# A change to a kernel

A Trainium2 kernel in raw Bass. Each change is traced through the code before it is run; then its result is given, and at the end why.

## The inputs

From the reference program:

~~~python
kernel_name = 'mk_prb_d4_jaxref_r8_e42a52'
~~~

The reference program's inputs, by name, type and shape:

~~~text
L0_attn_x: float32 [4, 512, 256]
L0_attn_A: float32 [256, 64]
L0_attn_B: float32 [256, 64]
L0_attn_C_w: float32 [256, 256]
L0_attn_C_b: float32 [256]
L0_attn_D_w: float32 [256, 256]
L0_attn_D_b: float32 [256]
L0_attn_log_delta: float32 [256]
L0_ffn_in_gamma: float32 [256]
L0_ffn_in_beta: float32 [256]
L0_ffn_agg_w: float32 [256, 256]
L0_ffn_agg_b: float32 [256]
L0_ffn_pn_gamma: float32 [256]
L0_ffn_pn_beta: float32 [256]
L0_ffn_d1_w: float32 [256, 1024]
L0_ffn_d1_b: float32 [1024]
L0_ffn_d2_w: float32 [1024, 256]
L0_ffn_d2_b: float32 [256]
L0_ffn_bc_w: float32 [256, 256]
L0_ffn_bc_b: float32 [256]
L0_ffn_gate_w: float32 [256, 256]
L0_ffn_gate_b: float32 [256]
L0_ffn_out_gamma: float32 [256]
L0_ffn_out_beta: float32 [256]
L1_ffn_gate_w: float32 [32, 256]
L1_ffn_gate_b: float32 [32]
L1_ffn_w_gate: float32 [32, 256, 128]
L1_ffn_b_gate: float32 [32, 128]
L1_ffn_w_up: float32 [32, 256, 128]
L1_ffn_b_up: float32 [32, 128]
L1_ffn_w_down: float32 [32, 128, 256]
L1_ffn_b_down: float32 [32, 256]
L2_attn_Wq: float32 [256, 1024]
L2_attn_Wk: float32 [256, 1024]
L2_attn_Wv: float32 [256, 2048]
L2_attn_Wg: float32 [256, 2048]
L2_attn_Ws: float32 [256, 1024]
L2_attn_Wo: float32 [2048, 256]
L2_attn_g_norm_weight: float32 [128]
L2_ffn_ln1_w: float32 [256]
L2_ffn_ln2_w: float32 [256]
L2_ffn_kv_d_w: float32 [256, 64]
L2_ffn_q_d_w: float32 [256, 64]
L2_ffn_k_u_w: float32 [64, 128]
L2_ffn_v_u_w: float32 [64, 256]
L2_ffn_q_u_w: float32 [64, 128]
L2_ffn_rope_k_w: float32 [256, 128]
L2_ffn_rope_q_w: float32 [64, 128]
L2_ffn_o_w: float32 [256, 256]
L2_ffn_sh_gate: float32 [256, 128]
L2_ffn_sh_up: float32 [256, 128]
L2_ffn_sh_down: float32 [128, 256]
L2_ffn_r_gate: float32 [7, 256, 128]
L2_ffn_r_up: float32 [7, 256, 128]
L2_ffn_r_down: float32 [7, 128, 256]
L2_ffn_router_w: float32 [256, 7]
L2_ffn_router_b: float32 [7]
L3_attn_qkv: float32 [256, 768]
L3_attn_o_proj: float32 [256, 256]
L3_attn_gamma: float32 [256]
L3_attn_beta: float32 [256]
L3_ffn_gate_w: float32 [256, 8]
L3_ffn_w0: float32 [8, 256, 512]
L3_ffn_w1: float32 [8, 256, 512]
L3_ffn_wo: float32 [8, 512, 256]
L3_ffn_decoder_segment_ids: int32 [4, 256]
L3_ffn_decoder_positions: int32 [4, 256]
~~~

## The kernel

This version passes the check below. Parts that the changes do not touch are left out, as marked.

~~~python
from contextlib import ExitStack
import numpy as np
import concourse.bass as bass
from concourse import mybir
F32 = mybir.dt.float32
ALU = mybir.AluOpType
ACT = mybir.ActivationFunctionType
AX = mybir.AxisListType
P = 128
ROW = 260
B, T, D = 4, 512, 256
TOK = B * T
# ... lines 13 to 27 left out
class Steps:
    def __init__(self, eng, sem, base=0, total=None):
        self.eng, self.sem, self.base, self.total, self.n = eng, sem, base, total, 0
    def __call__(self, instruction):
        instruction.then_inc(self.sem, 1)
        self.n += 1
        self.eng.wait_ge(self.sem, self.base + self.n)
    def close(self):
        assert self.total is None or self.n == self.total, self.n
def wait_apart(eng, sem, value, waited):
    eng.wait_ge(sem, value)
    eng.sem_inc(waited, 1)
# ... lines 40 to 42 left out
    def sem(self, name):
        handle = self.nc.alloc_semaphore(name=f"{self.name}_{name}")
        self.keep.append(handle)
        return handle
# ... lines 47 to 69 left out
def in_chunks(w):
    if len(w.shape) == 1:
        return w.rearrange("(c p) -> p c", p=P)
    return w.rearrange("(c p) n -> p c n", p=P)
def on_all_partitions(row, n):
    return row.unsqueeze(0).to_broadcast([n] + list(row.shape))
def token_rows(x, p):
# ... lines 77 to 96 stand in the diff
    do(eng.tensor_tensor(var[:], me, mo, ALU.subtract))
    do(eng.tensor_tensor(var[:], var[:], var[:], ALU.mult))
    do(eng.scalar_tensor_tensor(out=var[:], in0=raw[:, :, 2], scalar=4.0 / D, in1=var[:],
                                op0=ALU.mult, op1=ALU.add))
    do(eng.scalar_tensor_tensor(out=var[:], in0=raw[:, :, 5], scalar=4.0 / D, in1=var[:],
                                op0=ALU.mult, op1=ALU.add))
    if rms:
        do(eng.tensor_tensor(raw[:, :, 0], mean[:], mean[:], ALU.mult))
        do(eng.tensor_tensor(var[:], var[:], raw[:, :, 0], ALU.add))
    do(eng.tensor_scalar(mean[:], mean[:], 0.5, None, ALU.mult))
    do(eng.tensor_scalar(var[:], var[:], 0.25, eps, ALU.mult, ALU.add))
class Normalise:
    BANKS = 4
    def __init__(self, st, core, src, tok_out, out_T, eps, rms=False, gain=None, shift=None, also_load=None, ring=4,
                 turned=None, parts=2, row=None, banks=None):
        self.core, self.src, self.tok_out, self.out_T, self.eps, self.rms = core, src, tok_out, out_T, eps, rms
        self.gain, self.shift, self.also_load, self.ring, self.parts = gain, shift, also_load, ring, parts
        self.PER = TILES // parts
        self.raw = st.sb("raw", [P, TILES, 6])
        self.mean, self.var, self.rstd = (st.sb(n, [P, TILES]) for n in ("mean", "var", "rstd"))
        if tok_out is None and row is None:
# ... lines 118 to 120 left out
        if banks is None:
            self.turned = st.ps("turned", [P, self.BANKS, 512]) if turned is None else turned
# ... lines 123 to 129 left out
        self.n_gain = (gain is not None) + (shift is not None)
        self.do = None
    def row_of(self, t):
        return self.tok_out[:, t, :] if self.tok_out is not None else self.row[t % self.ring]
    def bank(self, t):
        return self.banks[t % len(self.banks)]
    def of(self, part):
        return range(part * self.PER, (part + 1) * self.PER)
    def sync(self, sp):
        for k, w in enumerate((self.gain, self.shift)):
            if w is not None:
                sp.dma_start(self.gs[:, k, :], in_chunks(w), allow_slow_non_contiguous=True).then_inc(self.gain_in, 16)
        if self.also_load is not None:
            self.also_load(sp)
    def part_stats(self, dve, part):
        raw, tiles = self.raw, slice(part * self.PER, (part + 1) * self.PER)
        if self.do is None:
            self.do = Steps(dve, self.dve_step)
        do = self.do
        for t in self.of(part):
            dve.bn_stats(raw[:, t, :], self.src[:, t, :]).then_inc(self.stats, 1)
        dve.wait_ge(self.stats, (part + 1) * self.PER)
        me, mo, m, x = raw[:, tiles, 1], raw[:, tiles, 4], self.mean[:, tiles], self.var[:, tiles]
        if self.rms:
            do(dve.tensor_tensor(raw[:, tiles, 0], me, me, ALU.mult))
            do(dve.tensor_tensor(raw[:, tiles, 3], mo, mo, ALU.mult))
            do(dve.tensor_tensor(x, raw[:, tiles, 0], raw[:, tiles, 3], ALU.add))
            do(dve.tensor_scalar(x, x, 2.0, None, ALU.mult))
        else:
            do(dve.tensor_tensor(x, me, mo, ALU.subtract))
            do(dve.tensor_tensor(x, x, x, ALU.mult))
        do(dve.scalar_tensor_tensor(out=x, in0=raw[:, tiles, 2], scalar=4.0 / D, in1=x, op0=ALU.mult, op1=ALU.add))
        do(dve.scalar_tensor_tensor(out=x, in0=raw[:, tiles, 5], scalar=4.0 / D, in1=x, op0=ALU.mult, op1=ALU.add))
        dve.tensor_scalar(x, x, 0.25, self.eps, ALU.mult, ALU.add).then_inc(self.var_ready, 1)
        if not self.rms:
            do(dve.tensor_tensor(m, me, mo, ALU.add))
            dve.tensor_scalar(m, m, 0.5, None, ALU.mult).then_inc(self.mean_ready, 1)
    def tile_row(self, dve, t):
# ... lines 168 to 171 left out
        if self.tok_out is None and t >= self.ring:
# ... lines 173 to 179 left out
    def part_rows(self, dve, part):
        for t in self.of(part):
            self.tile_row(dve, t)
    def vector(self, dve):
        for part in range(self.parts):
            self.part_stats(dve, part)
        for part in range(self.parts):
            self.part_rows(dve, part)
    def part_power(self, pool, part):
        tiles = slice(part * self.PER, (part + 1) * self.PER)
        pool.wait_ge(self.var_ready, part + 1)
        pool.tensor_tensor(self.rstd[:, tiles], self.var[:, tiles], self.core.consts[:, C_HALF:C_HALF + self.PER],
                           ALU.pow).then_inc(self.rstd_ready, 1)
    def gpsimd(self, pool):
        for part in range(self.parts):
            self.part_power(pool, part)
# ... lines 196 to 202 left out
    def tensor(self, pe, behind=None):
        for t in range(TILES):
            self.tile_turn(pe, t)
            if behind is not None and t >= 2:
                pe.wait_ge(self.rows_taken, t - 1)
                behind(t - 2)
        if behind is not None:
            for t in range(TILES - 2, TILES):
                pe.wait_ge(self.rows_taken, t + 1)
                behind(t)
    def tile_out(self, act, t):
        act.wait_ge(self.rows_turned, t + 1)
        out, turned = col_group(self.out_T, t // 2, t % 2), self.bank(t)[:, 0:D]
# ... lines 216 to 218 left out
        for c in range(DC):
            if self.shift is not None:
# ... lines 221 to 225 left out
    def scalar(self, act):
        act.preload_act_table(ACT.Identity)
        if self.n_gain:
            act.wait_ge(self.gain_in, 16 * self.n_gain)
        for t in range(TILES):
            self.tile_out(act, t)
class NormaliseSplit(Normalise):
    BEHIND, AT = 3, 8
    def __init__(self, st, core, src, tok_out, dst, eps, w):
        Normalise.__init__(self, st, core, src, tok_out, None, eps, also_load=w.load_first)
        self.dst, self.w, self.hi_out = dst, w, st.sem("hi_out")
    def vector(self, dve):
        for part in range(self.parts):
            self.part_stats(dve, part)
# ... lines 240 to 248 left out
    def gpsimd(self, pool):
        Normalise.gpsimd(self, pool)
        w = self.w
        pool.wait_ge(w.hi_ready, B)
        pool.tensor_tensor(w.parts.lo[:, 0, :], w.raw[:, 0, :], w.parts.hi[:, 0, :].bitcast(F32), ALU.subtract
                           ).then_inc(w.split, B)
    def scalar(self, act):
        w = self.w
        for t in range(TILES):
            if t == self.AT:
                act.wait_ge(w.arrived[0], 96)
                act.activation(w.parts.hi[:, 0, :], w.raw[:, 0, :], ACT.Copy).then_inc(w.hi_ready, B)
            act.wait_ge(self.rows_turned, t + 1)
            act.activation(col_group(self.dst.hi, t // 2, t % 2),
                           self.bank(t)[:, 0:D].rearrange("p (c q) -> p c q", c=DC), ACT.Copy).then_inc(self.hi_out, 1)
def normalise(nc, st, core, *args, **kw):
    in_stage(nc, Normalise(st, core, *args, **kw))
# ... lines 266 to 274 left out
class MixWeights:
    HIDDEN = 1024
    def __init__(self, st, dram):
        self.dram, HC = dram, self.HIDDEN // P
# ... lines 279 to 285 left out
    def load(self, sp):
        dram = self.dram
# ... lines 288 to 303 left out
def layer0_mix(nc, st, core, w, gsT, gateT, last_rows, also_store):
    sem = st.sem
# ... lines 306 to 322 left out
    FIRST, IN_STEP = 5, (1, 1, 1, 2)
# ... lines 324 to 326 left out
    with nc.Block() as block:
        @block.sync
        def _(sp):
            sp.dma_start(last_rows[:], core.xn[P - 1:P, 3::4, :]).then_inc(s["last_in"], 16)
            also_store(sp)
        @block.tensor
        def _(pe):
            def project(n):
                m, kind = n // 3, n % 3
                b, o = m // DC, m % DC
                here = core.xnT[:, :, b * T:(b + 1) * T]
# ... lines 338 to 363 left out
            for n in items(done, FIRST):
                project(n)
            done += FIRST
# ... lines 367 to 412 left out
        def _(act):
# ... lines 414 to 430 left out
            for n in items(done, FIRST):
                gates(n)
            done += FIRST
# ... lines 434 to 444 left out
        def _(pool):
            for n in range(KS + 1):
                pool.wait_ge(s["dve_step"], n * TSTEPS + 8)
                pool.tensor_tensor(rstd[:], var[:], core.consts[0:B, C_HALF:C_HALF + 1], ALU.pow
                                   ).then_inc(s["rstd_ready"], 1)
            pool.wait_ge(w.out_in, 32)
            for g in range(GROUPS):
                x = core.x[:, 2 * g:2 * g + 2, :]
                pool.tensor_tensor(x, x, w.out_norm[:, 1, :].unsqueeze(1).to_broadcast([P, 2, D]), ALU.add
                                   ).then_inc(s["x_shifted"], 1)
# ... lines 455 to 519 left out
def layer0_join(nc, st, core, w, gsT, gateT):
    sem = st.sem
    y, gain = core.xn, w.out_norm[:, 0, :]
# ... lines 523 to 532 left out
        def _(act):
            for c in range(DC):
                act.activation(diag[:, c, :], core.ident, ACT.Copy, scale=core.ab_sum[:, c:c + 1]
                               ).then_inc(s["diag_ready"], 1)
            for b in range(B):
                for c in range(DC):
                    act.activation(diag[:, DC * (b + 1) + c, :], core.ident, ACT.Copy, scale=core.bcT[:, c, b:b + 1]
                                   ).then_inc(s["diag_ready"], 1)
            for t in range(TILES):
                act.wait_ge(s["sums_back"], t + 1)
                if t >= SLOTS:
                    act.wait_ge(s["x_added"], t - SLOTS + 1)
                act.activation(row[:, t % SLOTS, :], sums[:, t % SLOTS, 0:D], ACT.Copy).then_inc(s["rows_copied"], 1)
        @block.tensor
        def _(pe):
            for t in range(TILES):
                b = t // TB
                pe.wait_ge(s["diag_ready"], DC * (b + 2))
                if t >= SLOTS:
                    pe.wait_ge(s["rows_copied"], t - SLOTS + 1)
                    pe.wait_ge(s["y_ready"], t - SLOTS + 1)
                for out, src, first, ready in ((sums, gsT, 0, s["sums_back"]), (ff, gateT, DC * (b + 1), s["ff_back"])):
                    for c in range(DC):
                        ins = pe.matmul(out[:, t % SLOTS, c * P:(c + 1) * P], col_group(src, t // 2, t % 2)[:, c, :],
                                        diag[:, first + c, :], start=True, stop=True)
                    ins.then_inc(ready, 1)
        @block.gpsimd
        def _(pool):
            for half in range(2):
                tiles = slice(half * HALF, (half + 1) * HALF)
                for t in range(half * HALF, (half + 1) * HALF):
                    pool.wait_ge(s["rows_copied"], t + 1)
                    pool.tensor_tensor(core.x[:, t, :], core.x[:, t, :], row[:, t % SLOTS, :], ALU.add
                                       ).then_inc(s["x_added"], 1)
                pool.wait_ge(s["var_ready"], half + 1)
                pool.tensor_tensor(rstd[:, tiles], var[:, tiles], core.consts[:, C_HALF:C_HALF + HALF], ALU.pow
                                   ).then_inc(s["rstd_ready"], 1)
# ... lines 570 to 605 left out
class Attention1:
    HD, H2, PAD = 16, 8, 32
    def __init__(self, st, core, slots, bank4):
        HD, H2, PAD = self.HD, self.H2, self.PAD
        self.core, self.slots = core, slots
        self.keys, self.e = st.sb("keys", [P, 2, DC, P]), st.sb("e", [P, 2, H2, P])
        self.vals, self.sums = st.sb("vals", [P, 2, H2, PAD]), st.sb("sums", [P, 2, DC, P])
        self.inv, self.part = st.sb("inv", [P, 2, H2]), st.sb("part", [P, 2, H2, HD])
# ... lines 614 to 621 left out
    def sync(self, sp):
        self.slots.load_rest(sp)
    def gpsimd(self, pool):
        pool.memset(self.vals[:], 1.0).then_inc(self.ones, 1)
# ... lines 626 to 664 left out
    def scalar(self, act):
        core, HD = self.core, self.HD
        def key_rows(g, p):
            act.activation(self.keys[:, p, :, :], col_group(core.xnT, g, p), ACT.Copy,
                           scale=core.consts[:, C_EVEN + p:C_EVEN + p + 1]).then_inc(self.keys_ready, 1)
        def value_rows(g, p):
            act.wait_ge(self.summed, 2 * g + p + 1)
            act.activation(self.vals[:, p, :, 0:HD],
                           self.own(core.xn[:, bass.ds(2 * g + p, 1), :].rearrange("q t d -> q (t d)"), p),
# ... lines 674 to 701 left out
    def vector(self, dve):
        core, HD, H2 = self.core, self.HD, self.H2
# ... lines 704 to 707 left out
        def finish(g, p):
# ... lines 709 to 713 left out
            dve.tensor_tensor(self.part[:, p, :, :], o[:, :, 0:HD],
# ... lines 715 to 718 left out
            dve.tensor_tensor(x, x, self.part[:, p, :, :], ALU.add).then_inc(self.tile_done, 1)
# ... lines 720 to 730 left out
class AbcWeights:
    WQ, WC = 3 * DC * P, 3 * DC * P + 2 * DC * 2 * P
    def __init__(self, st, dram, raw):
        self.dram, self.PV = dram, 2 * P
        self.raw, self.parts = raw, st.sb_parts("w", [P, 2, self.WC])
# ... lines 736 to 741 left out
    def load(self, sp, slot, hp):
# ... lines 743 to 752 left out
    def load_first(self, sp):
        for slot in range(2):
            self.load(sp, slot, slot)
def layer2_abc(nc, st, core, dram, a, w, aT, w2):
    sem = st.sem
# ... lines 758 to 762 left out
    w_raw, w_in_parts, w_o, w_qks, w_vg, load = w.raw, w.parts, w.o, w.qks, w.vg, w.load
# ... lines 764 to 774 left out
    on, gr = (st.sb(n, [P, 2, NCH, DV]) for n in ("on", "gr"))
# ... lines 776 to 782 left out
    names = ("once_in q_ready k_ready s_ready v_ready g_ready q_copied k_copied s_clipped e_ready "
             "c_ready r_ready v_copied tanh_ready gate_ready k_turned e_turned r_turned k_tok_ready e_tok_ready "
             "r_tok_ready scores_ready sm_ready hk_sums hk_step ok_ready hv_sums hv_step zeros logit_step ex_ready "
# ... lines 786 to 790 left out
    rn = Normalise(Stage(nc, st.keep, st.scope, "r2"), core, core.xn, None, aT, 1e-5, rms=True,
# ... lines 792 to 808 left out
    def rounds(eng, unit):
        for u in range(ROUNDS * PER):
            unit(u, u % PER, u == 0, u == ROUNDS * PER - 1)
    with nc.Block() as block:
        @block.sync
        def _(sp):
            sp.dma_start(gnorm[:], dram["L2_attn_g_norm_weight"].unsqueeze(1),
                         allow_slow_non_contiguous=True).then_inc(s["once_in"], 16)
            for i in range(1, ROUNDS):
                for slot in range(2):
                    sp.wait_ge(s["y_ready"], (i - 1) * PER + (slot + 1) * B)
                    load(sp, slot, i * 2 + slot)
            rn.sync(sp)
            sp.wait_ge(w_split, HP * B)
            w2.load(sp)
        @block.gpsimd
        def _(pool):
            pool.memset(hk[:], 0.0).then_inc(s["zeros"], 1)
# ... lines 827 to 852 left out
        def _(pe):
            pe.wait_ge(s["zeros"], 1)
# ... lines 855 to 977 left out
            def part(steps, u, k):
# ... lines 979 to 1084 left out
        def _(dve):
            dve.wait_ge(s["zeros"], 1)
# ... lines 1087 to 1201 left out
class Attention2Weights:
# ... lines 1203 to 1221 left out
    def load(self, sp):
        for dst, src in self.loads:
            sp.dma_start(dst, src).then_inc(self.loaded, 16)
def layer2_attention(nc, st, core, dram, aT, w):
    sem = st.sem
# ... lines 1227 to 1266 left out
        for pair in range(2):
# ... lines 1268 to 1299 left out
    with nc.Block() as block:
# ... lines 1301 to 1433 left out
        def _(sp):
            qn.sync(sp)
        @block.gpsimd
        def _(pool):
            pool.memset(v[:], 1.0).then_inc(s["zeros"], 1)
            pool.memset(nm[:], 0.0).then_inc(s["zeros"], 1)
            for n in range(4 * B):
                b, c, q = n // 4, n // 2 % 2, n % 2
                pool.wait_ge(s["rot_done"], n + 1)
                for p in range(2):
                    to = (keys, qm)[q][:, p, c, b * T:(b + 1) * T]
# ... lines 1445 to 1458 left out
            for b in range(B):
                wait_apart(pool, s["y_added"], b + 1, s["pool_waited"])
                x = core.x[:, 4 * b:4 * b + 4, :]
                pool.tensor_tensor(x, x, core.xn[:, 4 * b:4 * b + 4, :], ALU.add)
                qn.part_power(pool, b)
        @block.scalar
        def _(act):
# ... lines 1466 to 1469 left out
            act.wait_ge(s["zeros"], 1)
# ... lines 1471 to 1483 left out
            for g in range(G):
                for n, (pair, k) in enumerate(T_ORDER):
                    act.wait_ge(s["t_ready"], 6 * g + n + 1)
                    w = 2 * P if k == 2 else T
                    act.activation(probs[:, g % 2, 2 * pair:2 * pair + 2, T_AT[k]:T_AT[k] + w],
                                   slot["t", g, pair, k][:, :, 0:w], ACT.Exp).then_inc(s["exp_ready"], 1)
# ... lines 1490 to 1499 left out
        def _(dve):
# ... lines 1501 to 1515 left out
            dve.wait_ge(s["zeros"], 2)
# ... lines 1517 to 1521 left out
            for g in range(G):
# ... lines 1523 to 1525 left out
                for pair in range(2):
                    for i, (k, _) in enumerate(BESIDE):
                        n = 6 * g + 3 * pair + i
                        ps = slot["s", g, pair, k]
                        dve.wait_ge(s["s_ready"], n + 1)
                        if k == 0:
                            ins = dve.tensor_reduce(top[:, 2 * pair:2 * pair + 2, :],
                                                    ps.rearrange("q i (b k) -> q i b k", k=P), AX.X, ALU.max)
                        elif k == 1:
                            dve.tensor_reduce(past[:, 2 * pair:2 * pair + 2, 0], ps[:, :, 3 * P:4 * P], AX.X, ALU.max)
                            ins = dve.tensor_reduce(past[:, 2 * pair:2 * pair + 2, 2], ps[:, :, 0:3 * P], AX.X, ALU.max)
                        else:
                            ins = dve.tensor_reduce(past[:, 2 * pair:2 * pair + 2, 1], ps[:, :, 0:2 * P], AX.X, ALU.max)
# ... lines 1539 to 1559 left out
            for b in range(B + 2):
                if b < B:
                    normalise_heads(b)
                if b >= 2:
                    dve.wait_ge(s["y_ready"], b - 1)
                    xn = core.xn[:, 4 * (b - 2):4 * (b - 2) + 4, :]
                    dve.tensor_tensor(xn, slot["y", b - 2].rearrange("q i (k d) -> q (i k) d", d=D), xn, ALU.add
                                      ).then_inc(s["y_added"], 1)
                if b >= 3:
                    dve.wait_ge(s["y_added"], b - 2)
                    qn.part_stats(dve, b - 3)
                if b >= 4:
                    qn.part_rows(dve, b - 4)
            dve.wait_ge(s["y_added"], B)
            qn.part_stats(dve, B - 1)
            for part in (B - 2, B - 1):
                qn.part_rows(dve, part)
# ... lines 1577 to 1601 left out
def route(nc, st, core, spec, aT, cw, a, first_loads, first_hi, first_lo):
    sem = st.sem
    a_hi = sem("a_hi")
    R, K = spec.routed, spec.top
# ... lines 1606 to 1609 left out
    which = st.scope.enter_context(nc.sbuf_tensor(st.name + "_which", [P, TILES, 8], mybir.dt.uint32))
# ... lines 1611 to 1615 left out
    n_in = 16 * (1 + (spec.router_bias is not None))
    if spec.down_b is not None:
# ... lines 1618 to 1622 left out
    with nc.Block() as block:
        @block.sync
        def _(sp):
            sp.dma_start(w[:], in_chunks(spec.router)).then_inc(w_in, 16)
            if spec.router_bias is not None:
                sp.dma_start(bias[:], on_all_partitions(spec.router_bias, P)).then_inc(w_in, 16)
            if spec.down_b is not None:
                sp.dma_start(db[:], spec.down_b).then_inc(w_in, 16)
            first_loads(sp)
        @block.tensor
        def _(pe):
# ... lines 1634 to 1639 left out
            if spec.down_b is not None:
# ... lines 1641 to 1656 left out
        def _(pool):
            pool.wait_ge(a_hi, 1)
            pool.tensor_tensor(a.lo[:], aT[:], a.hi[:].bitcast(F32), ALU.subtract)
            first_lo(pool)
        @block.scalar
        def _(act):
            act.activation(a.hi[:], aT[:], ACT.Copy).then_inc(a_hi, 1)
            if spec.weigh == "sigmoid":
                act.wait_ge(step, 2)
                act.activation(scores[:, :, 0:R], scores[:, :, 0:R], ACT.Sigmoid).then_inc(act_done, 1)
            else:
                act.wait_ge(step, 2)
                act.activation(weight[:], weight[:], ACT.Exp).then_inc(act_done, 1)
            first_hi(act)
        @block.vector
        def _(dve):
# ... lines 1673 to 1677 left out
            if spec.router_bias is not None:
# ... lines 1679 to 1706 left out
            for k in range(K):
                to = cw[:, :, 0:R] if k == 0 else hit[:]
                do(dve.tensor_tensor(to, numbers, which[:, :, k:k + 1].to_broadcast([P, TILES, R]), ALU.is_equal))
                do(dve.tensor_tensor(to, to, weight[:, :, k:k + 1].to_broadcast([P, TILES, R]), ALU.mult))
                if k:
                    do(dve.tensor_tensor(cw[:, :, 0:R], cw[:, :, 0:R], hit[:], ALU.add))
            if spec.down_b is not None:
# ... lines 1714 to 1723 left out
def experts(nc, st, core, spec, aT):
    sem = st.sem
    E = spec.experts
    I = spec.gate.shape[2]
# ... lines 1728 to 1735 left out
    RING = 4
# ... lines 1737 to 1757 left out
    def load(sp, u, e):
# ... lines 1759 to 1762 left out
    def first_loads(sp):
        for u in range(U):
            load(sp, u, u)
# ... lines 1766 to 1784 left out
    py = st.ps("py", [P, 2, 4, D])
# ... lines 1786 to 1799 left out
    def rounds(eng, body):
        body(0, True, False)
        if ROUNDS > 2:
            with eng.Fori(1, ROUNDS - 1) as i:
                body(i, False, False)
        body(ROUNDS - 1, False, True)
    with nc.Block() as block:
        @block.sync
        def _(sp):
            def body(i, first, last):
                for u in range(U):
                    if not last:
                        sp.wait_ge(w_split, PIECES * U * i + PIECES * (u + 1))
                        load(sp, u, (i + 1) * U + u)
            rounds(sp, body)
# ... lines 1815 to 1887 left out
        def _(pool):
            def body(i, first, last):
                for k in range(STEPS):
                    if swiglu:
                        wait_apart(pool, u_taken, i * STEPS + k + 3, pool_waited)
                        pool.tensor_scalar(up[:, k % 2, :], up[:, k % 2, :], spec.limit, -spec.limit, ALU.min,
                                           ALU.max).then_inc(up_clipped, 1)
                    if piece_after(k) and not (last and k // PER == U - 1):
                        u, p = piece_after(k)
                        rest_of_weights(pool, u, p, i * U * PIECES + (k // PER + 1) * PIECES + p + 1)
            rounds(pool, body)
# ... lines 1899 to 1953 left out
class Slots:
    def __init__(self, nc, st, layer, spec):
        self.spec = spec
        self.E, self.K, self.I = spec.routed, spec.top, spec.gate.shape[2]
# ... lines 1958 to 1960 left out
        self.xs = nc.dram_tensor(layer + "_slots_in", [rows, ROW], F32).ap()
        self.ys = nc.dram_tensor(layer + "_pairs_out", [PAIR_ROWS + self.K * TOK, D], F32).ap()
        self.cleared, self.scattered, self.loaded = st.sem("cleared"), st.sem("scattered"), st.sem("loaded")
        self.router_in, self.ROUTER = st.sem("router_in"), 16 * (1 + (spec.router_bias is not None))
        self.CLEARS = 4
    def clear(self, sp, zeros):
        n = self.blocks // (2 * self.CLEARS)
        for k in range(self.CLEARS):
            to = self.xs[k * n * 2 * P:(k + 1) * n * 2 * P, :].rearrange("(n q i) d -> q n (i d)", q=P, i=2)
            sp.dma_start(to, zeros[:].unsqueeze(1).to_broadcast([P, n, 2 * ROW])).then_inc(self.cleared, 16)
    def place_pairs(self, st):
        u32 = mybir.dt.uint32
        self.weight = st.sb("weight", [P, TILES, self.K])
        self.cw = st.sb("cw", [P, TILES, self.E]) if self.spec.down_b is not None else None
# ... lines 1975 to 1979 left out
        self.router_b = st.sb("router_b", [P, self.E]) if self.spec.router_bias is not None else None
    def load_router(self, sp):
        sp.dma_start(self.router[:], in_chunks(self.spec.router)).then_inc(self.router_in, 16)
        if self.router_b is not None:
            sp.dma_start(self.router_b[:], on_all_partitions(self.spec.router_bias, P)).then_inc(self.router_in, 16)
    def scatter(self, pool, core, first, end):
        for n in range(first, end):
            k, t = n // TILES, n % TILES
            pool.indirect_dma_start(self.xs[:, :], bass.IndirectOffsetOnAxis(ap=self.row_of[:, k, t:t + 1], axis=0),
# ... lines 1989 to 2005 left out
        E, I = self.E, self.I
# ... lines 2007 to 2030 left out
class Slots3(Slots):
# ... lines 2032 to 2039 left out
    def load(self, sp):
        self.load_router(sp)
        for to, src, chunks in ((self.gate, self.spec.gate, DC), (self.up, self.spec.up, DC),
                                (self.down, self.spec.down, self.MC)):
            for c in range(chunks):
                sp.dma_start(to[:].rearrange("p e (c n) -> p e c n", c=chunks)[:, :, c, :],
                             src[:, c * P:(c + 1) * P, :].rearrange("e p n -> p e n")).then_inc(self.loaded, 16)
def slots_route(nc, st, core, r, aT, norm, beside=None, then=None):
    sem = st.sem
    spec, E, K, NB = r.spec, r.E, r.K, r.blocks
    biased, w, router_b = r.router_b is not None, r.router, r.router_b
    taken = 0
    def scratch(name, n):
        nonlocal taken
        if then is None:
# ... lines 2055 to 2058 left out
    which = st.scope.enter_context(nc.sbuf_tensor(st.name + "_which", [P, TILES, 8], mybir.dt.uint32))
# ... lines 2060 to 2078 left out
    with nc.Block() as block:
        @block.sync
        def _(sp):
            norm.sync(sp)
            r.load_in_route(sp)
            if beside is not None:
                beside.sync(sp)
            if then is not None:
                sp.wait_ge(s["scratch_free"], 1)
                then.sync(sp)
        @block.gpsimd
        def _(pool):
            pool.memset(ones[:], 1.0).then_inc(s["ones_ready"], 1)
            norm.gpsimd(pool)
            if beside is not None:
                beside.gpsimd(pool)
            if then is not None:
                then.gpsimd(pool)
                pool.wait_ge(r.cleared, 16 * r.CLEARS)
                for k in range(K):
                    pool.wait_ge(s["slots_ready"], k + 1)
                    r.scatter(pool, core, k * TILES, (k + 1) * TILES)
        @block.tensor
        def _(pe):
            def project(t):
                if t == 0:
                    pe.wait_ge(r.router_in, r.ROUTER)
                for c in range(DC):
                    ins = pe.matmul(logits[:, t, :], col_group(aT, t // 2, t % 2)[:, c, :], w[:, c, :],
                                    start=(c == 0), stop=(c == DC - 1))
                ins.then_inc(s["products"], 1)
            norm.tensor(pe, behind=project)
            if beside is not None:
                beside.tensor(pe)
            pe.wait_ge(s["ones_ready"], 1)
            pe.wait_ge(s["members"], 1)
            pe.matmul(place, behind[:], member, start=True, stop=False)
            pe.wait_ge(s["members"], 2)
            pe.matmul(counts[:, 0:E], ones[:], sofar[:, :, TILES - 1], start=True, stop=True
                      ).then_inc(s["counted"], 1)
            pe.matmul(place, ones[:], sofar.rearrange("p e t -> p t e"), start=False, stop=True
                      ).then_inc(s["ranked"], 1)
            if then is not None:
                then.tensor(pe)
        @block.scalar
        def _(act):
            norm.scalar(act)
            if beside is not None:
                beside.scalar(act)
            act.preload_act_table(ACT.Exp)
            act.wait_ge(s["centred"], 1)
            act.activation(r.weight[:], r.weight[:], ACT.Exp).then_inc(s["act_done"], 1)
            if r.cw is not None:
                act.wait_ge(s["centred"], 2)
                act.activation(r.cw[:], r.cw[:], ACT.Exp).then_inc(s["act_done"], 1)
            if then is not None:
                then.scalar(act)
        @block.vector
        def _(dve):
# ... lines 2138 to 2145 left out
            if beside is not None:
# ... lines 2147 to 2172 left out
            if r.cw is not None:
# ... lines 2174 to 2190 left out
            dve.wait_ge(s["act_done"], 1 + (r.cw is not None))
# ... lines 2192 to 2194 left out
            if r.cw is not None:
# ... lines 2196 to 2206 left out
            if then is not None:
# ... lines 2208 to 2213 left out
            for t in (2 * g, 2 * g + 1):
                if k:
                    dve.wait_ge(added, 2 * r.K * g + 2 * (k - 1) + t % 2 + 1)
                dve.scalar_tensor_tensor(out=core.x[:, t, :], in0=landed[:, t, k, :], scalar=r.weight[:, t, k:k + 1],
                                         in1=core.x[:, t, :], op0=ALU.mult, op1=ALU.add).then_inc(added, 1)
def slots_experts(nc, st, core, r):
    sem = st.sem
# ... lines 2221 to 2226 stand in the diff
    silu, h, hT = st.sb("silu", [P, 2, 2, I]), st.sb("h", [P, HR, 2, I]), st.sb("hT", [P, 2, 2 * P])
    yb = st.sb("yb", [P, YR, 2, D])
    hits, turn, spare = st.sb("hits", [P, CH, K - 1]), st.sb("turn", [P, CH]), st.sb("spare", [P, CH])
    STRIPS, QUADS = r.STRIPS, TILES // r.STRIPS
    cwT = yb[:].rearrange("p r j d -> p (r j d)")[:, 0:QUADS * P]
    landed = r.gate_up[:].rearrange("p (t e) c k i -> p t (e c k i)", t=TILES)[:, :, 0:K * D].rearrange(
        "p t (k d) -> p t k d", k=K)
    px, pgu = st.ps("px", [P, 2, 512]), st.ps("pgu", [P, 2, 512])
    ph, py = st.ps("ph", [P, 2, 512]), st.ps("py", [P, 2, 512])
# ... lines 2236 to 2239 left out
    x_in, stored = [sem(f"x_in{k}") for k in range(XR)], [sem(f"stored{k}") for k in range(YR)]
    back_in = [sem(f"back_in{g}") for g in range(GROUPS)]
    with nc.Block() as block:
        @block.sync
        def _(sp):
            sp.wait_ge(r.scattered, 16 * r.PAIRS)
            for c in range(CHUNKS):
# ... lines 2247 to 2254 stand in the diff
                sp.dma_start(landed[:, t], r.pair_rows(t)).then_inc(back_in[t // 2], 16)
        @block.tensor
        def _(pe):
# ... lines 2258 to 2264 stand in the diff
                    for k in range(DC):
                        ins = pe.transpose(px[:, i % 2, (j * DC + k) * P:(j * DC + k + 1) * P],
                                           xb[:, c % XR, (2 * i + j) % CH, k * P:(k + 1) * P], core.ident)
                ins.then_inc(s["x_turned"], 1)
            def experts_of(i):
                return [pe.value_load(r.owner_of[0:1, b:b + 1], min_val=0, max_val=E - 1) for b in (2 * i, 2 * i + 1)]
            def gate_up(i, experts):
# ... lines 2272 to 2362 left out
        def _(pool):
            for k, limit in enumerate((spec.limit, spec.limit + 1.0)):
                pool.memset(limits[:, k, :], limit).then_inc(s["limits_ready"], 1)
            for i in range(NP):
                pool.wait_ge(s["rows_found"], 2 * i // CH + 1)
                pool.wait_ge(s["y_copied"], i + 1)
                for j in range(2):
                    b = 2 * i + j
                    pool.indirect_dma_start(r.ys[:, :], bass.IndirectOffsetOnAxis(ap=r.to_row[:, b:b + 1], axis=0),
                                            yb[:, i % YR, j, :], None).then_inc(stored[i % YR], 16)
        @block.vector
        def _(dve):
# ... lines 2375 to 2400 left out
                    [P, 2, 2 * I]), ALU.min).then_inc(s["clipped"], 1)
            def hide(i):
                dve.wait_ge(s["clipped"], i + 1)
                dve.wait_ge(s["silu_ready"], i + 1)
                if i >= HR:
                    dve.wait_ge(s["h_turned"], i - HR + 1)
                dve.scalar_tensor_tensor(out=h[:, i % HR], in0=gu[:, i % GR, :, 1, :], scalar=1.0 - spec.limit,
# ... lines 2408 to 2414 stand in the diff
                if i < NP:
                    add_bias(i)
                if i >= 1:
                    hide(i - 1)
                if i < NP:
                    clip(i)
                    if 2 * i % CH == 0:
                        find_rows(2 * i // CH)
            add_pairs(dve, core, r, landed, back_in, s["added"])
def slots_experts3(nc, st, core, r, out):
    sem = st.sem
    E, K, I, MC, NB = r.E, r.K, r.I, r.MC, r.blocks
    RING = 4
    xb = st.sb("xb", [P, RING, 1, ROW])
# ... lines 2429 to 2435 left out
    px, ph, py = st.ps("px", [P, 512]), st.ps("ph", [P, 512]), st.ps("py", [P, 2, 512])
    names = ("x_turned x_copied gate_ready up_ready silu_ready h_ready h_turned h_copied y_ready y_copied rows_step rows_found added").split()
    s = {n: sem(n) for n in names}
    x_in, stored = [sem(f"x_in{k}") for k in range(RING)], [sem(f"stored{k}") for k in range(RING)]
    back_in, out_stored = [sem(f"back_in{g}") for g in range(GROUPS)], sem("out_stored")
    with nc.Block() as block:
        @block.sync
        def _(sp):
            sp.wait_ge(r.scattered, 16 * r.PAIRS)
            for b in range(NB):
                if b >= RING:
                    sp.wait_ge(s["x_turned"], b - RING + 1)
                    sp.wait_ge(s["rows_found"], b - RING + 1)
                sp.dma_start(xb[:, b % RING, 0, :], r.xs[b * P:(b + 1) * P, :]).then_inc(x_in[b % RING], 16)
            for k in range(RING):
                sp.wait_ge(stored[k], 16 * (NB // RING))
            for t in range(TILES):
                sp.dma_start(landed[:, t], r.pair_rows(t)).then_inc(back_in[t // 2], 16)
            for g in range(GROUPS):
                sp.wait_ge(s["added"], 2 * K * (g + 1))
                for p in range(2):
                    sp.dma_start(token_rows(out, p)[:, g, :], core.x[:, 2 * g + p, :]).then_inc(out_stored, 16)
            sp.wait_ge(out_stored, 32 * GROUPS)
        @block.gpsimd
        def _(pool):
            for b in range(NB):
                pool.wait_ge(s["rows_found"], b + 1)
                pool.wait_ge(s["y_copied"], b + 1)
                pool.indirect_dma_start(r.ys[:, :], bass.IndirectOffsetOnAxis(ap=r.to_row[:, b:b + 1], axis=0),
                                        yb[:, b % RING, :], None).then_inc(stored[b % RING], 16)
        @block.tensor
        def _(pe):
            pe.wait_ge(r.loaded, r.LOADED)
            def turn_x(b):
                pe.wait_ge(x_in[b % RING], 16 * (b // RING + 1))
                if b >= 1:
                    pe.wait_ge(s["x_copied"], b)
                for c in range(DC):
                    ins = pe.transpose(px[:, c * P:(c + 1) * P], xb[:, b % RING, 0, c * P:(c + 1) * P], core.ident)
# ... lines 2475 to 2547 left out
        def _(dve):
# ... lines 2549 to 2562 left out
            for b in range(NB + 1):
                if b >= 1:
                    copy_h(b - 1)
                if b < NB:
                    hide(b)
                    dve.wait_ge(x_in[b % RING], 16 * (b // RING + 1))
                    r.find_rows(find, dve, core, xb[:, b % RING, :, D:ROW], slice(b, b + 1), hits, turn, spare)
# ... lines 2570 to 2572 left out
class Attention3Weights:
    def __init__(self, st, dram):
        self.dram = dram
        self.qkvT, self.o = st.sb("qkvT", [P, 3 * DC, D]), st.sb("o_w", [P, DC, D])
        self.loaded = st.sem("loaded")
    def load(self, sp):
        sp.dma_start(self.qkvT[:], in_chunks(self.dram["L3_qkvT"])).then_inc(self.loaded, 16)
        sp.dma_start(self.o[:], in_chunks(self.dram["L3_attn_o_proj"])).then_inc(self.loaded, 16)
def layer3_attention(nc, st, core, weights, aT, slots):
    sem = st.sem
# ... lines 2583 to 2589 left out
    names = ("w_ready qk_copied vo_copied t_ready t_copied v_ready v_copied scores_ready score_masked max_ready "
             "exp_ready inv_ready prob_ready turned turned_copied zeros o_ready x_ready y_added").split()
# ... lines 2592 to 2596 left out
    with nc.Block() as block:
        @block.gpsimd
        def _(pool):
            for k in (1, 3):
                pool.memset(prT[:, k, (k - 1) * P:k * P], 0.0).then_inc(s["zeros"], 1)
            for b in range(B):
                x, xn = core.x[:, 4 * b:4 * b + 4, :], core.xn[:, 4 * b:4 * b + 4, :]
                pool.tensor_tensor(x, x, xn, ALU.add).then_inc(s["x_ready"], 1)
            PART = slots.PAIRS // (TB * B)
            for n in range(TB * B):
                pool.wait_ge(s["scores_ready"], n + 1)
                slots.scatter(pool, core, n * PART, (n + 1) * PART)
        @block.tensor
        def _(pe):
# ... lines 2611 to 2661 left out
            def out(b):
                pe.wait_ge(s["zeros"], 2)
# ... lines 2664 to 2755 left out
def build(nc, dram, out):
    with ExitStack() as keep:
        core, used, lasting = Core(), [], []
        def resident(name, shape):
            return keep.enter_context(nc.sbuf_tensor(name, shape, F32))
        core.x, core.rows = resident("x", [P, TILES, D]), resident("xn", [P, TILES, ROW])
        core.xn, core.marks = core.rows[:, :, 0:D], core.rows[:, :, D:ROW]
        core.consts = resident("consts", [P, C_END])
        core.ab_sum, core.bcT = resident("ab_sum", [P, DC]), resident("bcT", [P, DC, B])
        core.ident = core.consts[:, C_ID:C_ID + P]
        core.tri = core.consts[:, C_TRI:C_TRI + P]
        core.neg = core.consts[:, C_NEG:C_NEG + P]
        core.blk = core.consts[:, C_BLK:C_BLK + P]
        def run(name, f, *args, **kw):
            with ExitStack() as scope:
                f(nc, Stage(nc, used, scope, name), core, *args, **kw)
        def channel_major(scope, layer):
            return scope.enter_context(nc.sbuf_tensor(f"{layer}_xnT", [P, DC, TOK], F32))
        if 0 in LAYERS:
            with ExitStack() as scope:
                st = Stage(nc, used, scope, "l0")
                zeros = st.sb("zeros", [P, 2 * ROW])
# ... lines 2778 to 2786 stand in the diff
        if 1 in LAYERS:
            with ExitStack() as scope:
                r1.place(Stage(nc, used, scope, "f1"))
                with ExitStack() as inner:
                    core.xnT = channel_major(inner, "l1")
                    norm1 = Normalise(Stage(nc, used, inner, "n1"), core, core.x, core.xn, core.xnT, 1e-5,
                                      also_load=r1.load_first)
                    run("p1", slots_route, r1, core.xnT, norm1,
                        then=Attention1(Stage(nc, used, inner, "a1"), core, r1, norm1.turned))
                run("f1", slots_experts, r1)
        if 2 in LAYERS:
            release(nc, used)
            with ExitStack() as scope:
                st = Stage(nc, used, scope, "l2")
                aT = st.sb("aT", [P, DC, TOK])
                with ExitStack() as inner:
                    raw = Stage(nc, used, inner, "a2").sb("w_raw", [P, 2, AbcWeights.WC])
                    w2 = Attention2Weights(Stage(nc, used, inner, "b2"), dram, raw[:].rearrange("p s n -> p (s n)"))
                    with ExitStack() as linear:
                        a = Stage(nc, used, linear, "l2").sb_parts("xnT", [P, DC, TOK])
                        w = AbcWeights(Stage(nc, used, linear, "a2"), dram, raw)
                        run("n2", normalise_split, core.x, core.xn, a, 1e-5, w)
                        run("a2", layer2_abc, dram, a, w, aT, w2)
                    run("b2", layer2_attention, dram, aT, w2)
                run("f2", experts, layer2_spec(dram), aT)
        if 3 in LAYERS:
            release(nc, used)
            with ExitStack() as scope:
                r3.place(Stage(nc, used, scope, "f3"))
                with ExitStack() as inner:
                    aT = Stage(nc, used, inner, "l3").sb("aT", [P, DC, TOK])
                    w3 = Attention3Weights(Stage(nc, used, inner, "a3"), dram)
                    with ExitStack() as routing:
                        xnT = channel_major(routing, "l3")
                        norm3 = Normalise(Stage(nc, used, routing, "n3"), core, core.x, core.xn, xnT, 1e-5,
                                          also_load=r3.load)
                        own_norm = Normalise(Stage(nc, used, routing, "r3"), core, core.xn, None, aT, 1e-5,
                                             gain=dram["L3_attn_gamma"], shift=dram["L3_attn_beta"],
                                             also_load=w3.load, ring=TILES, turned=norm3.turned)
                        run("p3", slots_route, r3, xnT, norm3, beside=own_norm)
                    run("a3", layer3_attention, w3, aT, r3)
                run("f3", slots_experts3, r3, out)
def constants():
    c = np.zeros((P, C_END), np.float32)
# ... lines 2831 to 2850 left out
    cos, sin = np.ones((P, T), np.float32), np.zeros((P, T), np.float32)
# ... lines 2852 to 2890 left out
    dram = {n: nc.dram_tensor(n + "_dram", a.shape, mybir.dt.from_np(a.dtype), kind="ExternalInput").ap()
            for n, a in arrays.items()}
# ... lines 2893 to 2896 left out
~~~

## The check

Each version is built for the chip and then run in the instruction-level simulator with its race detector on. The run must end, and the outputs must be finite and agree with the reference within bounds. A version can fail by a data race, a semaphore race, a deadlock, NaN or inf, wrong values, a read of memory that it has not written, or a refusal by the build. The simulator fills memory that was never written with NaN and refuses most reads of bytes that still belong to an earlier tile. The race detector takes semaphore waits and drains, with what follows from them, as order. Queue order serves between TensorE's matmuls and transposes, except in the row-tile case below; on another engine it does not order a compute instruction's write after an earlier compute instruction's read, whatever the distance. It also counts as data races, when nothing orders them, two engines on one PSUM bank and 32-partition quadrant, reads included; two matmuls from different row tiles of one tiling mode into one bank and quadrant; and two Pool instructions in which different Q7 cores both read or both write the same 16 partitions, the cores being counted from each operand's start partition. A wait on an engine's compute instruction covers its earlier compute instructions. Most reads of SBUF or PSUM bytes last written under another tensor's name are refused, padding included.

## Change 1, to the kernel above

~~~diff
--- before.py
+++ after.py
@@ -77,20 +77,37 @@
     return x.rearrange("b t d -> (b t) d").rearrange("(g q p) d -> q g p d", q=P, p=2)[:, :, p, :]
 def col_group(t, g, p):
     return t[:].rearrange("d c (g q p) -> d c g q p", q=P, p=2)[:, :, g, :, p]
-def setup(nc, st, core, dram, zeros):
+def setup(nc, st, core, dram, zeros, out_T, also_load):
     sem = st.sem
-    consts_in, x_in = sem("consts_in"), sem("x_in")
+    LOADS = 4
+    consts_in, x_in = sem("consts_in"), [sem(f"x_in{k}") for k in range(2)]
+    n = Normalise(st, core, core.x, core.xn, out_T, 1e-5, also_load=also_load)
+    pairs = dram["L0_attn_x"].rearrange("b t d -> (b t) d").rearrange("(g q p) d -> q g (p d)", q=P, p=2)
     with nc.Block() as block:
         @block.sync
         def _(sp):
             sp.dma_start(core.consts[:], dram["consts"]).then_inc(consts_in, 16)
-            for p in range(2):
-                sp.dma_start(core.x[:, p::2, :], token_rows(dram["L0_attn_x"], p)).then_inc(x_in, 16)
-            sp.wait_ge(consts_in, 16)
-            sp.wait_ge(x_in, 32)
+            for k in range(LOADS):
+                to = core.x[:, 4 * k:4 * k + 4, :].rearrange("q (g p) d -> q g (p d)", p=2)
+                sp.dma_start(to, pairs[:, 2 * k:2 * k + 2, :]).then_inc(x_in[k // 2], 16)
+            n.sync(sp)
         @block.gpsimd
         def _(pool):
             pool.memset(zeros[:], 0.0)
+            pool.wait_ge(consts_in, 16)
+            n.gpsimd(pool)
+        @block.vector
+        def _(dve):
+            for part in range(n.parts):
+                dve.wait_ge(x_in[part], 32)
+                n.part_stats(dve, part)
+            for part in range(n.parts):
+                n.part_rows(dve, part)
+        @block.tensor
+        def _(pe):
+            pe.wait_ge(consts_in, 16)
+            n.tensor(pe)
+        block.scalar(n.scalar)
 def small_stats(do, eng, raw, mean, var, eps, rms):
     me, mo = raw[:, :, 1], raw[:, :, 4]
     do(eng.tensor_tensor(mean[:], me, mo, ALU.add))
@@ -2221,6 +2238,11 @@
     spec, E, K, I, NB = r.spec, r.E, r.K, r.I, r.blocks
     NP, CH, XR, GR, HR, YR = NB // 2, 8, 2, 2, 3, 3
     CHUNKS = NB // CH
+    FIRST = CH // 2
+    def landed_by(c, pair=None):
+        if c == 0 and pair is not None:
+            return 16 * (pair + 1)
+        return 16 * (c // XR + 1) + (16 * (FIRST - 1) if c % XR == 0 else 0)
     xb = st.sb("xb", [P, XR, CH, ROW])
     xT = st.sb("xT", [P, 2, 2 * DC * P])
     gu, limits = st.sb("gu", [P, GR, 2, 2, I]), st.sb("limits", [P, 2, I])
@@ -2247,8 +2269,12 @@
                 if c >= XR:
                     sp.wait_ge(s["x_turned"], CH // 2 * (c - XR + 1))
                     sp.wait_ge(s["rows_found"], c - XR + 1)
-                sp.dma_start(xb[:, c % XR], r.xs[c * CH * P:(c + 1) * CH * P, :].rearrange("(b q) d -> q b d", q=P)
-                             ).then_inc(x_in[c % XR], 16)
+                n = FIRST if c == 0 else 1
+                for k in range(n):
+                    some = CH // n
+                    sp.dma_start(xb[:, c % XR, k * some:(k + 1) * some],
+                                 r.xs[(c * CH + k * some) * P:(c * CH + (k + 1) * some) * P, :].rearrange(
+                                     "(b q) d -> q b d", q=P)).then_inc(x_in[c % XR], 16)
             for k in range(YR):
                 sp.wait_ge(stored[k], 32 * (NP // YR))
             for t in range(TILES):
@@ -2258,7 +2284,7 @@
             pe.wait_ge(r.loaded, r.LOADED)
             def turn_x(i):
                 c = 2 * i // CH
-                pe.wait_ge(x_in[c % XR], 16 * (c // XR + 1))
+                pe.wait_ge(x_in[c % XR], landed_by(c, i % (CH // 2)))
                 if i >= 2:
                     pe.wait_ge(s["x_copied"], i - 1)
                 for j in range(2):
@@ -2408,7 +2434,7 @@
                                          in1=silu[:, i % 2], op0=ALU.max, op1=ALU.mult).then_inc(s["h_ready"], 1)
             find = Steps(dve, s["rows_step"])
             def find_rows(c):
-                dve.wait_ge(x_in[c % XR], 16 * (c // XR + 1))
+                dve.wait_ge(x_in[c % XR], landed_by(c))
                 r.find_rows(find, dve, core, xb[:, c % XR, :, D:ROW], slice(c * CH, (c + 1) * CH), hits, turn, spare)
                 dve.sem_inc(s["rows_found"], 1)
             for i in range(NP + 1):
@@ -2778,9 +2804,8 @@
                 r1 = Slots1(nc, st, "l1", layer1_spec(dram))
                 r3 = Slots3(nc, Stage(nc, lasting, scope, "f3"), "l3", layer3_spec(dram))
                 w0 = MixWeights(Stage(nc, used, scope, "m0"), dram)
-                run("s", setup, dram, zeros)
                 core.xnT = channel_major(scope, "l0")
-                run("n0", normalise, core.x, core.xn, core.xnT, 1e-5, also_load=w0.load)
+                run("s", setup, dram, zeros, core.xnT, w0.load)
                 gsT, gateT, last_rows = st.sb("gsT", [P, DC, TOK]), st.sb("gateT", [P, DC, TOK]), st.sb("last", [B, D])
                 run("m0", layer0_mix, w0, gsT, gateT, last_rows, lambda sp: (r1.clear(sp, zeros), r3.clear(sp, zeros)))
                 run("j0", layer0_join, w0, gsT, gateT)
~~~

### Trace

1. The diff, hunk by hunk.
   - `setup` takes `out_T` and `also_load`, builds a `Normalise` in stage "s", splits the load of `core.x` into 4 DMAs on two semaphores, and runs the normalisation in the same block.
   - `slots_experts` gains `FIRST = CH // 2` and `landed_by`.
   - The sync queue cuts chunk 0 into 4 DMAs into `xb[:, 0, 2k:2k+2]`, all incrementing `x_in[0]`.
   - `turn_x` waits for `landed_by(c, i % (CH // 2))`.
   - `find_rows` waits for `landed_by(c)`.
   - `build` allocates `core.xnT` before `setup` and drops the separate run "n0".

2. The `core.x` load. For k = 0 the destination is tiles 0..3, regrouped as 2 groups of (p d). The source is `pairs[:, 0:2, :]`, where group g, partition q, half p is token 256g + 2q + p. `token_rows` gives the same map: tile 2g + p, partition q. At k = 3 the destination is tiles 12..15 and the source is groups 6..7. The 4 loads cover 16 tiles and 8 groups. In `core.x` two adjacent tiles are contiguous, so `(p d)` is a legal merge, and dim 0 remains the partition.

3. Do the part waits cover the reads? `x_in[k // 2]` takes k = 0, 1 on the first semaphore and k = 2, 3 on the second. `parts=2` gives `PER` = 8, so part 0 reads tiles 0..7, which are loads 0 and 1. `dve.wait_ge(x_in[part], 32)` requires both full counts, 16 + 16. Two DMAs share a semaphore here, but only the sum of everything issued on it is awaited, so no partial arrival can meet it. The second part has the same arithmetic. Closed by the value 32.

4. The removed waits: `sp.wait_ge(consts_in, 16)` and `sp.wait_ge(x_in, 32)`. Printed readers of the constants in this block are Pool (`C_HALF` in `part_power`) and TensorE (the identity for the row turns). Each now waits for `consts_in` at 16 before its `n.` call. The printed VectorE statistics read `core.x`, `raw`, `mean` and `var`. The unseen lines of `tile_row` and `tile_out` cannot be checked for a use of the constants. Both x semaphores and the constants are fully awaited by some engine in the block, so no such load is left in flight at its end.

5. Pool: `pool.memset(zeros[:], 0.0)` now precedes the wait and `part_power`. The memset writes `zeros`, while the power reads `var` and constants and writes `rstd`, so no bytes are shared. `var_ready` orders the power behind VectorE. `zeros` is read first in `layer0_mix`, a later block, with the memset in the same block as before.

6. Space and names. "n0" already ran beside `xnT`, `w0` and `zeros`, so its scratch and the four PSUM banks of `turned` are not new at the peak. Semaphores grow by one: `x_in` becomes `x_in0` and `x_in1`. The semaphore sum cannot be formed from printed lines. `block.scalar(n.scalar)` hands over a bound method taking the engine, and `n.tensor(pe)` has `behind=None`, as its definition allows.

7. Chunk loads in `slots_experts`. With CH = 8 and XR = 2, c = 0 gives n = 4, some = 2. The destinations are `xb[:, 0, 0:2]`, `2:4`, `4:6`, `6:8`, and the source rows are 0..255, 256..511, 512..767, 768..1023. For c = 1, n = 1, some = 8, rows 1024..2047. For c = 2 the same expression gives rows 2048..3071. Indices agree with the old single DMA.

8. Final totals per chunk. `x_in[0]` reaches 64 after chunk 0. `landed_by(0)` = 16 + 48 = 64, so `find_rows(0)` waits for everything. Chunk 1 on `x_in[1]` gives 16. Chunk 2 gives 16·2 + 48 = 80 = 64 + 16. Chunk 4 gives 96. Chunk 2 is issued only after `x_turned` reaches 4 and `rows_found` reaches 1, and `rows_found` follows the wait for 64, so the count is settled at 64 before chunk 2 adds to it. These totals hold to the last chunk, and none is unreachable, so no hang arises here.

9. The partial waits in chunk 0. `turn_x(0)` waits for 16, `turn_x(1)` for 32, `turn_x(2)` for 48, `turn_x(3)` for 64. Which DMAs can supply the first 16? The loop `for k in range(n)` issues all four `sp.dma_start(...).then_inc(x_in[c % XR], 16)` with no wait between them. Four transfers are in flight on one semaphore.

10. Does the queue order settle it? The Trainium skill's DMA page states that a DMA's 16 is gathered from up to 16 engines that finish independently, and that with two in-flight DMAs on one semaphore the earlier one's threshold can be met by increments of the later one. Each 128-partition copy uses 16 engines. If 15 engines have finished k = 0 and one of those has also finished k = 1, the count is 16 while one engine's 8 partitions of `xb[:, 0, 0:2]` are still outstanding. `pe.transpose(px[...], xb[:, 0, 0, ...])` may then start.

11. Does another wait on TensorE close it before `turn_x(0)`? The preceding printed line is `pe.wait_ge(r.loaded, r.LOADED)`, which counts weight loads, not these transfers. `x_copied` is asked for only from i = 2. The full wait of 64 in `find_rows(0)` is on VectorE, and no printed line passes it to TensorE before `turn_x(0)`. So 16, 32 and 48 are each thresholds that different increments can meet. Only 64 at i = 3 is sound.

12. Contrast within the file: `loaded` by `r.LOADED`, `arrived[0]` by 96 and the `stored` total are waits for whole counts, and the old chunk loads put one transfer at a time on each `x_in`. The new thresholds are the first printed ones below the sum in flight.

13. Weighing. The setup hunk closes on its printed waits. The chunk 0 waits remain open: the count at `turn_x(0)` is ambiguous by construction, which is a semaphore race before it is anything else. The unordered read of `xb` is its consequence and could be reported as a data race instead. Wrong values need an actual late engine. The forecast is a semaphore race on `x_in[0]` in `slots_experts`.

Verdict before the run: it fails with a semaphore race (chance of passing: 10 in 100).

### Result

The version failed with a semaphore race.

~~~text
SemaphoreRace: PE (I-2177) waits for semaphore $212 f1_x_in0 >= 16, which can be met by SP (I-2079) (incremented it to 16) and also by SP (I-2082) (incremented it to 64): on hardware the wait may pass after either.
~~~

## Trying a fix

Steps 9 to 11 found it: the PE's wait for `f1_x_in0 >= 16` is `turn_x(0)`, and SP's I-2079 and I-2082 are two of chunk 0's unspaced loads. Each piece needs its own semaphore; spacing the loads would lose their overlap. Setup's waits for 32 are whole counts.

~~~diff
--- before.py
+++ after.py
@@ -2240,8 +2240,9 @@
     CHUNKS = NB // CH
     FIRST = CH // 2
-    def landed_by(c, pair=None):
-        if c == 0 and pair is not None:
-            return 16 * (pair + 1)
-        return 16 * (c // XR + 1) + (16 * (FIRST - 1) if c % XR == 0 else 0)
+    def landing(c, k):
+        return first_in[k - 1] if c == 0 and k else x_in[c % XR]
+    def wait_landed(eng, c, pieces=range(FIRST)):
+        for k in pieces if c == 0 else (0,):
+            eng.wait_ge(landing(c, k), 16 * (c // XR + 1))
     xb = st.sb("xb", [P, XR, CH, ROW])
     xT = st.sb("xT", [P, 2, 2 * DC * P])
@@ -2261,4 +2262,5 @@
     s = {n: sem(n) for n in names}
     x_in, stored = [sem(f"x_in{k}") for k in range(XR)], [sem(f"stored{k}") for k in range(YR)]
+    first_in = [sem(f"first_in{k}") for k in range(1, FIRST)]
     back_in = [sem(f"back_in{g}") for g in range(GROUPS)]
     with nc.Block() as block:
@@ -2275,5 +2277,5 @@
                     sp.dma_start(xb[:, c % XR, k * some:(k + 1) * some],
                                  r.xs[(c * CH + k * some) * P:(c * CH + (k + 1) * some) * P, :].rearrange(
-                                     "(b q) d -> q b d", q=P)).then_inc(x_in[c % XR], 16)
+                                     "(b q) d -> q b d", q=P)).then_inc(landing(c, k), 16)
             for k in range(YR):
                 sp.wait_ge(stored[k], 32 * (NP // YR))
@@ -2285,5 +2287,5 @@
             def turn_x(i):
                 c = 2 * i // CH
-                pe.wait_ge(x_in[c % XR], landed_by(c, i % (CH // 2)))
+                wait_landed(pe, c, (i % (CH // 2),))
                 if i >= 2:
                     pe.wait_ge(s["x_copied"], i - 1)
@@ -2435,5 +2437,5 @@
             find = Steps(dve, s["rows_step"])
             def find_rows(c):
-                dve.wait_ge(x_in[c % XR], landed_by(c))
+                wait_landed(dve, c)
                 r.find_rows(find, dve, core, xb[:, c % XR, :, D:ROW], slice(c * CH, (c + 1) * CH), hits, turn, spare)
                 dve.sem_inc(s["rows_found"], 1)
~~~

Each chunk 0 piece now reaches 16 on its own semaphore, and `turn_x(i)` reads only piece i. `find_rows(0)` waits for all four. Chunk 2 raises `x_in[0]` to 32 only behind `x_turned` and `rows_found`, hence after the waits for 16. Three more semaphores are the main risk, since the total rests on left-out lines; a fault in the merged setup block may also have been hidden. Passing is likely. Chance of passing: 84 in 100.

The patched version passed the check.

The run confirms that chunk 0's four transfers pass with a semaphore each, and that three more semaphores fit. It does not test the setup hunk alone, and the patched version was not run on a chip. The patch cures the fault: in chunk 0 `turn_x(i)` waits for its own piece, `find_rows(0)` for all four. It gives up three semaphores and no part of the change; the printed code shows no other place to mend.

## Why change 1 failed

The deciding rule is on the Trainium skill's DMA page: a transfer's 16 is gathered from engines that finish independently, so transfers in flight on one semaphore can fill each other's count.

Before the change each chunk was one transfer, and the next on its semaphore was issued only behind `x_turned` and `rows_found`, so `16 * (c // XR + 1)` named exactly one transfer.

A chip could be harmed too: by that page the count can pass while part of a piece is still stale, so a transpose can read old bytes of `xb`. This was not run on a chip.

The trace in hindsight. Steps 9 to 11 decided it, and they hold. Step 13's doubt, data race or semaphore race, is settled for the first report. Step 4 lists TensorE's use of the identity among the printed readers, though the body of `tile_turn` is left out. Step 12 calls `r.LOADED` and the 96 on `arrived[0]` whole counts, though the lines that would show it are left out; the verdict does not rest on them.

Steps 4 and 6 left open the unprinted lines of `tile_row` and `tile_out` and the semaphore total. The patched version keeps the new `setup` and adds three semaphores, so neither made the check fail.

To carry over. When several transfers share a semaphore, pieces of one load or not, check for each wait that every increment it does not count is ordered after the wait or after the increments it counts. Where that fails, the threshold does not identify which transfer landed: wait for the whole sum in flight, order the transfers, or give each its own semaphore.
